# Sharing the gate-weight one-hot products between the Vector engine and GpSimd, with the first transposed-block subtraction issued earlier

A Trainium2 kernel in raw Bass, reviewed for correctness before it was run.

## The reference

~~~python
import numpy as np
import jax
import jax.numpy as jnp
def _softmax(x, axis=-1):
    return jax.nn.softmax(x, axis=axis)
def _gelu(x):
    return jax.nn.gelu(x, approximate=True)
def _silu(x):
    return jax.nn.silu(x)
def _sigmoid(x):
    return jax.nn.sigmoid(x)
def _layernorm(x, axis=-1, eps=1e-05):
    m = jnp.mean(x, axis=axis, keepdims=True)
    v = jnp.var(x, axis=axis, keepdims=True)
    return (x - m) / jnp.sqrt(v + eps)
def _scatter_add(tgt, idx, src, axis=0):
    return tgt.at[idx].add(src)
def _segment_sum(src, seg, n):
    return jax.ops.segment_sum(src, seg, n)
kernel_name = 'mk_xattn_ffn_d1_seqx_r4_89651b'
def setup_inputs(seed: int=0):
    np.random.seed(seed)
    _w = jnp.asarray
    def _rec_inputs():
        import jax
        import jax.numpy as jnp
        _rk = jax.random.key(seed)
        x = -0.0003929 + 0.9999 * jax.random.normal(jax.random.fold_in(_rk, 1), (4, 512, 256), jnp.float32)
        _lenS = 512 - jax.random.randint(jax.random.fold_in(_rk, 7), (4,), 0, max(1, 512 // 4) + 1, jnp.int32)
        _lenS2 = 512 - jax.random.randint(jax.random.fold_in(_rk, 8), (4,), 0, max(1, 512 // 4) + 1, jnp.int32)
        _ctx_1024P = jax.random.normal(jax.random.fold_in(_rk, 11), (4, 16, 256), jnp.float32)
        _ctx_1024c = jax.random.dirichlet(jax.random.fold_in(_rk, 511), 0.3 * jnp.ones((16,), jnp.float32), (4, 512))
        _ctx_1024t = jnp.einsum('bsk,bkd->bsd', _ctx_1024c, _ctx_1024P)
        _ctx_1024t = _ctx_1024t * jax.lax.rsqrt(jnp.mean(jnp.square(_ctx_1024t)) + 1e-12) * 0.953939
        ctx_1024 = 2.81802e-05 + 1.00001 * (_ctx_1024t + 0.3 * jax.random.normal(jax.random.fold_in(_rk, 611), (4, 512, 256), jnp.float32))
        return (x, ctx_1024)
    x, ctx_1024 = _rec_inputs()
    def _L0_xattn_setup():
        import jax, jax.numpy as jnp
        import numpy as np
        D_MODEL = 256
        N_HEADS = 16
        TOP_K = 3
        key = jax.random.key(seed)
        ks = jax.random.split(key, 12)
        B, L = (4, 1024)
        s = 0.02
        inp = {'q': jax.random.normal(ks[0], (B, L, D_MODEL), jnp.float32), 'k': jax.random.normal(ks[1], (B, L, D_MODEL), jnp.float32), 'v': jax.random.normal(ks[2], (B, L, D_MODEL), jnp.float32), 'Wq': jax.random.normal(ks[3], (D_MODEL, D_MODEL), jnp.float32) * s, 'bq': jax.random.normal(ks[4], (D_MODEL,), jnp.float32) * s, 'Wk': jax.random.normal(ks[5], (D_MODEL, D_MODEL), jnp.float32) * s, 'bk': jax.random.normal(ks[6], (D_MODEL,), jnp.float32) * s, 'Wv': jax.random.normal(ks[7], (D_MODEL, D_MODEL), jnp.float32) * s, 'bv': jax.random.normal(ks[8], (D_MODEL,), jnp.float32) * s, 'Wo': jax.random.normal(ks[9], (D_MODEL, D_MODEL), jnp.float32) * s, 'bo': jax.random.normal(ks[10], (D_MODEL,), jnp.float32) * s}
        return inp
    _L0_xattn_all = _L0_xattn_setup()
    _L0_xattn_in = {k: v for k, v in _L0_xattn_all.items() if k in ('Wq', 'bq', 'Wk', 'bk', 'Wv', 'bv', 'Wo', 'bo')}
    del _L0_xattn_all
    def _L0_ffn_setup():
        import jax, jax.numpy as jnp
        import numpy as np
        E, TOP_K, D, H = (8, 2, 256, 512)
        B, S = (2, 512)
        key = jax.random.key(seed)
        ks = jax.random.split(key, 10)
        s = 0.02
        return {'x': jax.random.normal(ks[0], (B, S, D), dtype=jnp.float32), 'gate_w': jax.random.normal(ks[1], (E, D), dtype=jnp.float32) * s, 'gate_b': jnp.zeros((E,), dtype=jnp.float32), 'w0': jax.random.normal(ks[2], (E, H, D), dtype=jnp.float32) * s, 'b0': jnp.zeros((E, H), dtype=jnp.float32), 'w1': jax.random.normal(ks[3], (E, H, D), dtype=jnp.float32) * s, 'b1': jnp.zeros((E, H), dtype=jnp.float32), 'w2': jax.random.normal(ks[4], (E, D, H), dtype=jnp.float32) * s, 'b2': jnp.zeros((E, D), dtype=jnp.float32)}
    _L0_ffn_all = _L0_ffn_setup()
    _L0_ffn_in = {k: v for k, v in _L0_ffn_all.items() if k in ('gate_w', 'gate_b', 'w0', 'b0', 'w1', 'b1', 'w2', 'b2')}
    del _L0_ffn_all
    return {'x': x, 'ctx_1024': ctx_1024, 'L0_xattn_Wq': _L0_xattn_in['Wq'], 'L0_xattn_bq': _L0_xattn_in['bq'], 'L0_xattn_Wk': _L0_xattn_in['Wk'], 'L0_xattn_bk': _L0_xattn_in['bk'], 'L0_xattn_Wv': _L0_xattn_in['Wv'], 'L0_xattn_bv': _L0_xattn_in['bv'], 'L0_xattn_Wo': _L0_xattn_in['Wo'], 'L0_xattn_bo': _L0_xattn_in['bo'], 'L0_ffn_gate_w': _L0_ffn_in['gate_w'], 'L0_ffn_gate_b': _L0_ffn_in['gate_b'], 'L0_ffn_w0': _L0_ffn_in['w0'], 'L0_ffn_b0': _L0_ffn_in['b0'], 'L0_ffn_w1': _L0_ffn_in['w1'], 'L0_ffn_b1': _L0_ffn_in['b1'], 'L0_ffn_w2': _L0_ffn_in['w2'], 'L0_ffn_b2': _L0_ffn_in['b2']}
def reference(x, ctx_1024, L0_xattn_Wq, L0_xattn_bq, L0_xattn_Wk, L0_xattn_bk, L0_xattn_Wv, L0_xattn_bv, L0_xattn_Wo, L0_xattn_bo, L0_ffn_gate_w, L0_ffn_gate_b, L0_ffn_w0, L0_ffn_b0, L0_ffn_w1, L0_ffn_b1, L0_ffn_w2, L0_ffn_b2):
    import jax
    import jax.numpy as jnp
    def _L0_xattn_ref(q, k, v, Wq, bq, Wk, bk, Wv, bv, Wo, bo):
        import jax, jax.numpy as jnp
        import numpy as np
        D_MODEL = 256
        N_HEADS = 16
        TOP_K = 3
        B, L, _ = q.shape
        H, D = (N_HEADS, D_MODEL // N_HEADS)
        tk = min(TOP_K, L)
        def proj(x, W, b):
            return (x @ W.T + b).reshape(B, L, H, D).transpose(0, 2, 1, 3)
        Q = proj(q, Wq, bq)
        K = proj(k, Wk, bk)
        V = proj(v, Wv, bv)
        Qf = jnp.fft.rfft(Q, axis=2)
        Kf = jnp.fft.rfft(K, axis=2)
        corr = jnp.fft.irfft(Qf * jnp.conj(Kf), n=L, axis=2)
        corr_mean = corr.mean(axis=-1)
        weights, delays = jax.lax.top_k(corr_mean, tk)
        w = jax.nn.softmax(weights, axis=-1)
        idx = (jnp.arange(L)[None, None, None, :] - delays[..., None]) % L
        rolled = jnp.take_along_axis(V[:, :, None, :, :], idx[..., None], axis=3)
        out = jnp.einsum('bhk,bhkld->bhld', w, rolled)
        out = out.transpose(0, 2, 1, 3).reshape(B, L, H * D)
        return out @ Wo.T + bo
    def _L0_ffn_ref(x, gate_w, gate_b, w0, b0, w1, b1, w2, b2):
        import jax, jax.numpy as jnp
        import numpy as np
        E, TOP_K, D, H = (8, 2, 256, 512)
        B, S = (2, 512)
        Bn, Sq, Dv = x.shape
        xt = x.reshape(-1, Dv)
        logits = xt @ gate_w.T + gate_b
        top_v, top_i = jax.lax.top_k(logits, TOP_K)
        h0 = jnp.einsum('td,ehd->eth', xt, w0) + b0[:, None, :]
        h1 = jnp.einsum('td,ehd->eth', xt, w1) + b1[:, None, :]
        act = h0 * jax.nn.silu(h1)
        out_all = jnp.einsum('eth,edh->etd', act, w2) + b2[:, None, :]
        out_te = jnp.transpose(out_all, (1, 0, 2))
        sel = jnp.take_along_axis(out_te, top_i[:, :, None], axis=1)
        w = jax.nn.softmax(top_v, axis=-1)[:, :, None]
        out = (w * sel).sum(axis=1)
        return out.reshape(Bn, Sq, Dv)
    x = x + _L0_xattn_ref(_layernorm(x, axis=-1), ctx_1024, ctx_1024, L0_xattn_Wq, L0_xattn_bq, L0_xattn_Wk, L0_xattn_bk, L0_xattn_Wv, L0_xattn_bv, L0_xattn_Wo, L0_xattn_bo)
    x = x + _L0_ffn_ref(_layernorm(x, axis=-1), L0_ffn_gate_w, L0_ffn_gate_b, L0_ffn_w0, L0_ffn_b0, L0_ffn_w1, L0_ffn_b1, L0_ffn_w2, L0_ffn_b2)
    return x
_drawn_inputs = setup_inputs
def setup_inputs(seed=0):
    import zlib
    import numpy as np
    out = dict(_drawn_inputs(seed))
    spreads = {'L0_ffn_gate_b': (0.0, 0.1),
     'L0_ffn_b0': (0.0, 0.8),
     'L0_ffn_b1': (0.0, 0.8),
     'L0_ffn_b2': (0.0, 0.1)}
    factors = {'L0_xattn_bq': 200.0,
     'L0_xattn_bk': 200.0,
     'L0_xattn_bv': 6.212,
     'L0_ffn_w0': 3.155,
     'L0_ffn_w1': 3.177,
     'L0_ffn_w2': 3.009}
    for name, (base, spread) in spreads.items():
        noise = np.random.default_rng([zlib.crc32(name.encode()), seed]).standard_normal(out[name].shape)
        drawn = base * np.exp(spread * noise) if base else spread * noise
        out[name] = jnp.asarray(drawn.astype(out[name].dtype))
    for name, factor in factors.items():
        out[name] = (out[name] * factor).astype(out[name].dtype)
    return out
~~~

## The kernel before

This version passed the check below.

Parts that the change does not touch are left out, as marked.

~~~python
from contextlib import ExitStack
import concourse.bass as bass
from concourse import mybir
P = 128
ALU = mybir.AluOpType
ACT = mybir.ActivationFunctionType
F32 = mybir.dt.float32
F32R = mybir.dt.float32r
BF16 = mybir.dt.bfloat16
I32 = mybir.dt.int32
U32 = mybir.dt.uint32
AX_X = mybir.AxisListType.X
B, L, D = 4, 512, 256
H, HD = 16, 16
E, FH = 8, 512
TOPK = 3
HALF = L // 2
DT = D // P
TILES = B * L // P
TPB = L // P
NPAIR = B * H
EPS = 1e-5
KINDS = 4
BLOCKS = (2 * B * L + E * (P - 1)) // P
RING = 3
BLOCKS_PAD = BLOCKS + 2
W01 = 2 * DT * FH
W2 = (FH // P) * D
BCOLS = 2 * FH + D
FAR = 4096.0
HOTS = 3
PAD = -3.0e38
C_FWD = 0
C_INV = C_FWD + 3 * 256
C_TABS = C_INV + KINDS * 256
C_ID = 0
C_IND = C_ID + P
C_TRI = C_IND + 16
C_ONE = C_TRI + P
C_IOTA = C_ONE + P
C_PART = C_IOTA + P
C_THR = C_PART + 1
C_TILE = C_THR + TILES
C_ROW = C_TILE + TILES
C_END = C_ROW + 1
def build(nc, x, ctx_in, wqkvo, bqk, bvo, gate_w, gate_b, w_01, w_2, b_ffn, tabs, const, out):
    with ExitStack() as ctx:
        def sem(name):
            return ctx.enter_context(nc.semaphore(name))
        KB16 = TILES * D * 4
        AT_WH, AT_WL, AT_W2 = 0, E * W01 * 4, 2 * E * W01 * 4
        AT_C, AT_F = AT_WH + E * W01 * 2, AT_WH + E * W01 * 2 + KB16
        AT_D, AT_E = AT_WL + E * W01 * 2, AT_WL + E * W01 * 2 + KB16
        AT_XS, AT_G = AT_W2, AT_W2 + KB16
        AT_B = AT_W2 + E * W2 * 4
        AT_TABS = AT_B + TILES * D * 4
        AT_WATT = AT_TABS + C_TABS * 4
        AT_RT = AT_WATT + 4 * DT * D * 4
        AT_BHOT = AT_RT + 12 * TILES * E * 4
        AT_CST = AT_BHOT + RING * P * 4
        AT_SMALL = (AT_CST + C_END * 4 + 31) // 32 * 32
# ... lines 62 to 108 left out
        HALF_E = DT * FH
        EARLY = 4
        EXPERTS = [*range(EARLY), 5, 4, 6, 7]
        HALVES = [2 * e + m for e in EXPERTS for m in range(2)]
        N_EARLY, N_MID = 2 * EARLY, 2 * EARLY + 2
# ... lines 114 to 130 left out
        W_ = L + 8
# ... lines 132 to 164 left out
        pairs_b = small("pairs_b", [P, TILES * E], BF16)
        g_part = small("g_part", [P, HOTS, 2 * TILES], BF16)
        g_rest = small("g_rest", [P, 2 * TILES])
        NS = 2 * TILES
        hots = at("hots", AT_B, [P, NS * (P + HOTS * BLOCKS)], BF16)
        pos_hot = hots[:, 0:NS * P].rearrange("p (n s) -> p n s", s=P)
        blk_hot = hots[:, NS * P:].rearrange("p (v n s) -> p v n s", v=HOTS, s=BLOCKS)
        eb_t = at("eb_t", AT_WATT + 4096, [P, BLOCKS_PAD * E])[:, :]
        eb = small("eb", [P, BLOCKS_PAD])
# ... lines 174 to 178 left out
        GT = 4
        gate_t = at("gate_t", AT_WATT, [P, GT * 2 * D])[:, :].rearrange("p (n c t) -> p n c t", n=GT, c=DT * 2)
        bias_raw = buf_g[0:64, 1024:1024 + BCOLS]
        bias_hi = at("bias_hi", AT_G + 4 * (1024 + BCOLS), [64, BCOLS], F32R)
        sil = [at(f"sil{n}", o, [P, FH])[:, :]
               for n, o in enumerate((AT_RT + W2 * 4, AT_WATT + 2 * RING * D * 4, AT_B))]
        act_hi = at("act_hi", AT_B + RING * FH * 4, [P, FH // P, P], F32R)
        act_lo = at("act_lo", AT_B + (RING + 1) * FH * 4, [P, FH // P, P], F32R)
        w2_hi = at("w2_hi", AT_B + (RING + 2) * FH * 4, [P, W2], F32R)
        w2_lo = at("w2_lo", AT_RT, [P, W2], F32R)
        w2_hi_last = at("w2_hi_last", AT_B + FH * 4, [P, W2], F32R)
        w2_lo_last = wl[:, 0:W2]
        xg = [at(f"xg{n}", AT_WATT + n * D * 4, [P, D])[:, :] for n in range(RING)]
        yb = [at(f"yb{n}", AT_WATT + (RING + n) * D * 4, [P, D])[:, :] for n in range(RING)]
        f_bias = at("f_bias", AT_TABS, [P, BCOLS], F32R)
        xt_hi = at("xt_hi", AT_TABS + BCOLS * 4, [P, DT, P], F32R)
        xt_lo = at("xt_lo", AT_TABS + (BCOLS + D) * 4, [P, DT, P], F32R)
        bhot = [at(f"bhot{n}", AT_BHOT + n * P * 4, [P, P], F32R) for n in range(RING)]
        xn2_dram = nc.dram_tensor("xn2_dram", [B * L, D], F32).ap()
        out_rows = out.rearrange("b l d -> (b l) d")
        ps = [ctx.enter_context(nc.psum_tensor(f"ps{n}", [P, 512], F32)) for n in range(8)]
        lg_t = [at(f"lg_t{n}", o, [E, 2 * P])[:, :] for n, o in enumerate((AT_RT + 10 * TILES * E * 4, AT_BHOT))]
        gate_bank = [ps[n] for n in (0, 1, 3, 4)]
        logit_bank = [ps[2], ps[5]]
        s_fzero, s_xn2v = sem("s_fzero"), sem("s_xn2v")
        s_fwd, s_inv, s_zeros = sem("s_fwd"), sem("s_inv"), sem("s_zeros")
        s_wk = sem("s_wk")
        s_cst, s_watt, s_small, s_fb = sem("s_cst"), sem("s_watt"), sem("s_small"), sem("s_fb")
        s_x = [sem(f"s_xin{b}") for b in range(B)]
        s_c = [sem(f"s_cin{b}") for b in range(B)]
        s_uvc0, s_uvc, s_uvx = sem("s_uvc0"), sem("s_uvc"), sem("s_uvx")
        s_xn, s_xbo = sem("s_xn"), sem("s_xbo")
        s_var, s_sd = sem("s_var"), sem("s_sd")
        s_fill, s_evac = sem("s_fill"), sem("s_evac")
        s_bias = sem("s_bias")
        s_prod, s_heads, s_pt = sem("s_prod"), sem("s_heads"), sem("s_pt")
        s_corr, s_ceo = sem("s_corr"), sem("s_ceo")
        s_neg, s_exp, s_wuv = sem("s_neg"), sem("s_exp"), sem("s_wuv")
        s_wtr, s_wt, s_wsp, s_wse, s_wtab = sem("s_wtr"), sem("s_wt"), sem("s_wsp"), sem("s_wse"), sem("s_wtab")
        s_yre, s_yim, s_yim0, s_vb = sem("s_yre"), sem("s_yim"), sem("s_yim0"), sem("s_vb")
        s_z, s_zc, s_zt, s_o, s_x1 = sem("s_z"), sem("s_zc"), sem("s_zt"), sem("s_o"), sem("s_x1")
        s_xn2, s_gt, s_gtc, s_lg = sem("s_xn2"), sem("s_gt"), sem("s_gtc"), sem("s_lg")
        s_lgr, s_lgc, s_bhi = sem("s_lgr"), sem("s_lgc"), sem("s_bhi")
        s_m12, s_rexp, s_hot = sem("s_m12"), sem("s_rexp"), sem("s_hot")
        s_count, s_rank = sem("s_count"), sem("s_rank")
        s_rowd, s_outd = sem("s_rowd"), sem("s_outd")
        s_slot, s_idxp, s_idx = sem("s_slot"), sem("s_idxp"), sem("s_idx")
        s_fbias, s_blkhot, s_tilehot, s_parthot = sem("s_fbias"), sem("s_blkhot"), sem("s_tilehot"), sem("s_parthot")
        s_eb = sem("s_eb")
        s_gparts, s_gp, s_gs = sem("s_gparts"), sem("s_gp"), sem("s_gs")
        v_step, p_step = sem("v_step"), sem("p_step")
        s_raw = [sem(f"s_raw{e}") for e in range(E)]
        s_hi, s_lo, s_w2, s_xth = sem("s_hi"), sem("s_lo"), sem("s_w2"), sem("s_xth")
        s_rstd, s_warm, s_used, s_zt2 = sem("s_rstd"), sem("s_warm"), sem("s_used"), sem("s_zt2")
        s_xg = [sem(f"s_xg{n}") for n in range(RING)]
        s_xtp, s_xtc, s_bh = sem("s_xtp"), sem("s_xtc"), sem("s_bh")
        s_h1, s_h0, s_sil, s_act = sem("s_h1"), sem("s_h0"), sem("s_sil"), sem("s_act")
        s_w2h, s_w2l, s_atp, s_ath, s_atl = sem("s_w2h"), sem("s_w2l"), sem("s_atp"), sem("s_ath"), sem("s_atl")
        s_yp, s_yb = sem("s_yp"), sem("s_yb")
        s_sc = sem("s_sc")
        block = ctx.enter_context(nc.Block())
        def chain(eng, step):
            n = [0]
            def link(ins):
                n[0] += 1
                ins.then_inc(step, 1)
                eng.wait_ge(step, n[0])
            return link
        def fold(op, link, src, uv, b, done):
            lo, hi = src[:, b * TPB:b * TPB + 2, :], src[:, b * TPB + 2:b * TPB + 4, :]
            op(uv[:, b, 1], lo, hi, ALU.subtract).then_inc(done, 1)
            link(op(lo, lo, hi, ALU.add))
            op(uv[:, b, 0, 0], lo[:, 0], lo[:, 1], ALU.add).then_inc(done, 1)
            op(uv[:, b, 0, 1], lo[:, 0], lo[:, 1], ALU.subtract).then_inc(done, 1)
        ORDER = [("c", b, i) for b in range(B) for i in range(DT)]
        STEPS = [("k", 0), ("x", 0), ("k", 1), ("x", 1), ("q", 0), ("k", 2), ("x", 2), ("q", 1),
                 ("x", 3), ("q", 2), ("k", 3), ("q", 3)]
        ORDER += [(kind, b, i) for kind, b in STEPS for i in range(DT)]
        N_QK = len(ORDER)
        ORDER += [("v", b, i) for b in range(B) for i in range(2)]
        def until(kind, b):
            return max(n for n, f in enumerate(ORDER) if f[:2] == (kind, b)) + 1
        V_AHEAD = 2
        FILL_BANKS = [ps[n] for n in (0, 1, 2, 3, 6, 7)]
        NB = len(FILL_BANKS)
        FILLS = len(ORDER)
        @block.sync
        def _(sp):
            cv = ctx_in.rearrange("b (a p) d -> b p a d", p=P)
            xv = x.rearrange("b (a p) d -> b p a d", p=P)
            for b in range(B + 1):
                if b < B:
                    sp.dma_start(cs[:, b * TPB:(b + 1) * TPB, :], cv[b]).then_inc(s_c[b], 16)
                if b:
                    sp.dma_start(xs[:, (b - 1) * TPB:b * TPB, :], xv[b - 1]).then_inc(s_x[b - 1], 16)
                if b == 2:
                    sp.dma_start(w_att[:, 1].rearrange("p c j -> p (c j)"), wqkvo[1]).then_inc(s_wk, 16)
            sp.dma_start(w_att[:, 0].rearrange("p c j -> p (c j)"), wqkvo[0]).then_inc(s_watt, 16)
            sp.dma_start(w_att[:, 2:4].rearrange("p n c j -> p n (c j)"),
                         wqkvo[2:4].rearrange("n p m -> p n m")).then_inc(s_watt, 16)
            sp.dma_start(cst[:, :], const).then_inc(s_cst, 16)
# ... lines 280 to 309 left out
            sp.dma_start(w2[:, E * W2 // 2:].rearrange("p (e w) -> p e w", w=W2),
                         w_2[E // 2:E].rearrange("e p w -> p e w")).then_inc(s_w2, 16)
        @block.gpsimd
        def _(pool):
            link = chain(pool, p_step)
            def split_lo(k):
                pool.wait_ge(s_hi, k + 1)
                c = slice(HALVES[k] * HALF_E, (HALVES[k] + 1) * HALF_E)
                nc.gpsimd.tensor_tensor(wl[:, c], raw_w[:, c], wh[:, c].bitcast(F32), ALU.subtract).then_inc(s_lo, 1)
            for b in range(2, B):
                pool.wait_ge(s_c[b], 16)
                fold(nc.gpsimd.tensor_tensor, link, cs, uv_c, b, s_uvc)
            pool.wait_ge(s_small, 16 * 5)
            nc.gpsimd.tensor_scalar(qk_bias[:, :, :], qk_bias[:, :, :], float(L), None, ALU.mult).then_inc(s_bias, 1)
            nc.gpsimd.tensor_scalar(v_bias[:, :], v_bias[:, :], float(L), None, ALU.mult).then_inc(s_bias, 1)
            for k in range(N_EARLY):
                split_lo(k)
            pool.wait_ge(s_xn, B)
            for t in range(TILES):
                nc.gpsimd.tensor_tensor(xs[:, t, :], xs[:, t, :], o_bias[:, :], ALU.add).then_inc(s_xbo, 1)
            def y_im(b):
                pool.wait_ge(s_vb, b + 1)
                v = v_spec[:, b].rearrange("p (o r) (h e) -> p o r h e", o=2, e=HD)
                w = w_spec[:, :, b * H:(b + 1) * H].rearrange("p (o r) h -> p o r h", o=2)
                wim = w[:, :, 1, :].unsqueeze(3).broadcast_to([P, 2, H, HD])
                wre2 = w_re2[:, :, b * H:(b + 1) * H].unsqueeze(3).broadcast_to([P, 2, H, HD])
                t3 = y_tmp[2].rearrange("p (o h e) -> p o h e", o=2, e=HD)
                t4 = y_tmp[3].rearrange("p (o h e) -> p o h e", o=2, e=HD)
                yim = y_spec[b % 2].rearrange("p (o r) (h e) -> p o r h e", o=2, e=HD)[:, :, 1]
                halves = range(2) if b else range(1)
                for o in halves:
                    if b == 1 and o == 1:
                        pool.wait_ge(s_yim0, 1)
                    nc.gpsimd.tensor_tensor(t3[:, o], v[:, o, 0], wim[:, o], ALU.mult)
                    ins = nc.gpsimd.tensor_tensor(t4[:, o], v[:, o, 1], wre2[:, o], ALU.mult)
                link(ins)
                if b >= 2:
                    pool.wait_ge(s_z, DT * (b - 1))
                for o in halves:
                    nc.gpsimd.tensor_tensor(yim[:, o], t3[:, o], t4[:, o], ALU.add).then_inc(s_yim, 1)
                pool.wait_ge(s_yim, 2 * b + 1)
            def z_second(b):
                for jt in range(DT):
                    n = b * DT + jt
                    pool.wait_ge(s_zc, n + 1)
                    z = z_tmp[n % 4]
                    nc.gpsimd.tensor_tensor(zt[:, jt, b, HALF:L], z[:, 0:HALF], z[:, HALF:L],
                                            ALU.subtract).then_inc(s_zt2, 1)
            pool.wait_ge(s_wtab, 1)
            y_im(0)
            for b in range(B):
                if b + 1 < B:
                    y_im(b + 1)
                z_second(b)
            for k in range(N_EARLY, 2 * E):
                split_lo(k)
                if k == N_MID:
                    pool.wait_ge(s_bhi, 1)
                    pool.wait_ge(s_lo, k + 1)
                    nc.gpsimd.tensor_tensor(f_bias[32:32 + E, :], bias_raw[32:32 + E, :],
                                            bias_hi[32:32 + E, :].bitcast(F32), ALU.subtract).then_inc(s_fbias, 1)
                    pool.wait_ge(s_fbias, 2)
            pool.wait_ge(s_blkhot, 1)
            for k in range(2):
                sl = slice(k * TILES, (k + 1) * TILES)
                nc.gpsimd.tensor_tensor(blk_hot[:, 1, sl], blk_hot[:, 2, sl],
                                        tile_b[:, :].unsqueeze(2).broadcast_to([P, TILES, BLOCKS]),
                                        ALU.mult).then_inc(s_tilehot, 1)
            def gather(i):
                nc.gpsimd.indirect_dma_start(
                    out=xg[i % RING], out_offset=None, in_=xn2_dram,
                    in_offset=bass.IndirectOffsetOnAxis(idx[:, 0, i:i + 1], axis=0)).then_inc(s_xg[i % RING], 16)
            pool.wait_ge(s_idx, 1)
            pool.wait_ge(s_rowd, 16 * B)
            for i in range(RING):
                gather(i)
            pool.wait_ge(s_xtp, 1)
            gather(RING)
            pool.wait_ge(s_outd, 16 * B)
            pool.wait_ge(s_idx, 2)
            for i in range(BLOCKS):
                if i + RING + 1 < BLOCKS:
                    pool.wait_ge(s_xtp, i + 2)
                    gather(i + RING + 1)
                pool.wait_ge(s_yb, i + 1)
                if i:
                    pool.wait_ge(s_sc, 16 * i)
                nc.gpsimd.indirect_dma_start(
                    out=out_rows, out_offset=bass.IndirectOffsetOnAxis(idx[:, 1, i:i + 1], axis=0),
                    in_=yb[i % RING], in_offset=None, bounds_check=B * L - 1, oob_is_err=False,
                    compute_op=ALU.add).then_inc(s_sc, 16)
            pool.wait_ge(s_sc, 16 * BLOCKS)
        @block.scalar
        def _(act):
            act.dma_start(tab[:, 0:C_INV], tabs[:, 0:C_INV]).then_inc(s_fwd, 16)
            act.dma_start(qk_bias[:, :, :].rearrange("p n c -> p (n c)"), bqk).then_inc(s_small, 16)
            act.dma_start(v_bias[:, :], bvo[0:1, :]).then_inc(s_small, 16)
            act.dma_start(o_bias[:, :], bvo[1:2, :].broadcast_to([P, D])).then_inc(s_small, 16)
            act.dma_start(gw[:, :, :], gate_w.rearrange("(c p) e -> p c e", p=P)).then_inc(s_small, 16)
            act.dma_start(gb[:, :], gate_b.broadcast_to([P, E])).then_inc(s_small, 16)
            def copy(o, i):
                return nc.scalar.activation(o, i, ACT.Copy)
            def split_hi(k):
                act.wait_ge(s_raw[HALVES[k] // 2], 16)
                c = slice(HALVES[k] * HALF_E, (HALVES[k] + 1) * HALF_E)
                copy(wh[:, c], raw_w[:, c]).then_inc(s_hi, 1)
            def root(n):
                act.wait_ge(s_var, n + 1)
                b = n % B
                nc.scalar.activation(sd[:, b * TPB:(b + 1) * TPB], var[:, b * TPB:(b + 1) * TPB],
                                     ACT.Sqrt).then_inc(s_sd, 1)
            def norm(n, src, dst, done, tiles=TPB):
                b = n % B
                act.wait_ge(s_rstd, n + 1)
                for t in range(b * TPB, b * TPB + tiles):
                    ins = nc.scalar.activation(dst[:, t, 0:D], src[:, t, :], ACT.Identity,
                                               scale=rstd[:, t:t + 1], bias=nmr[:, t:t + 1])
                ins.then_inc(done, 1)
            def evacuate(n):
                act.wait_ge(s_fill, n + 1)
                bank = FILL_BANKS[n % NB]
                kind, b, i = ORDER[n]
                if kind == "c":
                    dst = c_spec[:, i, b, :]
                elif kind == "x":
                    if b == 0 and i == 0:
                        act.wait_ge(s_uvc0, 6)
                        act.wait_ge(s_uvc, 3 * (B - 2))
                    dst = x_spec[:, i, b, :]
# ... lines 439 to 544 left out
            act.wait_ge(s_blkhot, 1)
            nc.scalar.activation(blk_hot[:, 0], blk_hot[:, 2], ACT.Copy, scale=part_no).then_inc(s_parthot, 1)
            def xt_out(i):
                act.wait_ge(s_xtp, i + 1)
# ... lines 549 to 593 left out
        def _(dve):
# ... lines 595 to 697 left out
            def y_re(b):
# ... lines 699 to 704 left out
                for o in range(2):
                    wre = w[:, o, 0, :].unsqueeze(2).broadcast_to([P, H, HD])
                    wim = w[:, o, 1, :].unsqueeze(2).broadcast_to([P, H, HD])
                    tt(t1[:, o], v[:, o, 0], wre, ALU.mult)
                    ins = tt(t2[:, o], v[:, o, 1], wim, ALU.mult)
# ... lines 710 to 714 left out
                if b == 0:
                    t3, t4 = (y_tmp[n].rearrange("p (o h e) -> p o h e", o=2, e=HD)[:, 1] for n in (2, 3))
                    tt(t3, v[:, 1, 0], w[:, 1, 1, :].unsqueeze(2).broadcast_to([P, H, HD]), ALU.mult)
                    link(tt(t4, v[:, 1, 1], w_re2[:, 1, 0:H].unsqueeze(2).broadcast_to([P, H, HD]), ALU.mult))
                    yim = y_spec[0].rearrange("p (o r) (h e) -> p o r h e", o=2, e=HD)[:, 1, 1]
                    tt(yim, t3, t4, ALU.add).then_inc(s_yim0, 1)
# ... lines 721 to 741 left out
            value_bias(3)
            e_row = iota[:, 0:E].unsqueeze(2).broadcast_to([P, E, E])
            e_col = iota[:, 0:E].unsqueeze(1).broadcast_to([P, E, E])
            tt(up_to[:, 0:E, :], e_row, e_col, ALU.is_gt)
            tt(up_to[:, E:2 * E, :], e_row, e_col, ALU.is_ge)
# ... lines 747 to 783 left out
            def bias_hot(i, n):
                ts(bhot[n][:, :], ones, e_hot[:, bass.ds(i, 1)], None, ALU.mult).then_inc(s_bh, 1)
            def xt_low(i):
                dve.wait_ge(s_xth, i + 1)
                tt(xt_lo[:, :, :].rearrange("p c t -> p (c t)"), ps[4][:, 0:D],
# ... lines 789 to 807 left out
            def over_e(a):
                return a.unsqueeze(2).broadcast_to([P, TILES, E])
            def over_t(a):
                return a.unsqueeze(1).broadcast_to([P, TILES, E])
            dve.wait_ge(s_lg, TILES // 2)
            link(tt(te(lg), te(ps[6][:, 0:TILES * E]), over_t(gb[:, :]), ALU.add))
# ... lines 814 to 829 left out
            dve.wait_ge(s_count, 1)
            n_e = ps[6][:, 0:E]
            nb3 = nbt[:, :].rearrange("p (e t) -> p e t", e=E)
            link(tt(nb3, n_e.unsqueeze(2).broadcast_to([P, E, TILES]),
                    thresholds.unsqueeze(1).broadcast_to([P, E, TILES]), ALU.is_gt))
            link(nc.vector.tensor_reduce(r8[:, 0, :], nb3, AX_X, ALU.add))
            link(tt(up_to_sum[:, :, :], up_to[:, :, :],
                    r8[:, 0, :].unsqueeze(1).broadcast_to([P, 2 * E, E]), ALU.mult))
            link(nc.vector.tensor_reduce(r8[:, 1:3, :].rearrange("p k e -> p (k e)"), up_to_sum[:, :, :],
                                         AX_X, ALU.add))
            starts, ends = r8[:, 1, :], r8[:, 2, :]
            dve.wait_ge(s_rank, 1)
            link(nc.vector.scalar_tensor_tensor(out=te(rank), in0=over_t(starts), scalar=float(P),
                                                in1=te(ps[3][:, 0:P]), op0=ALU.mult, op1=ALU.add))
            link(tt(rt[:, 8:10, :], rt[:, 2:4, :], rank.unsqueeze(1).broadcast_to([P, 2, TILES * E]), ALU.mult))
            link(nc.vector.tensor_reduce(slot_f[:, :], rt[:, 8:10, :].rearrange("p k (t e) -> p (k t) e", e=E),
                                         AX_X, ALU.add))
            link(nc.vector.tensor_copy(slot_i[:, 0, :], slot_f[:, :]))
            nc.vector.tensor_single_scalar(slot_i[:, 1, :], slot_i[:, 0, :], 7, ALU.arith_shift_right)
            link(nc.vector.tensor_single_scalar(slot_i[:, 2, :], slot_i[:, 0, :], P - 1, ALU.bitwise_and))
            link(nc.vector.tensor_copy(slot_b[:, :, :], slot_i[:, 1:3, :]))
            dve.wait_ge(s_rowd, 16 * B)
            hot = blk_hot[:, 2]
            tt(hot, slot_b[:, 0, :].unsqueeze(2).broadcast_to([P, NS, BLOCKS]),
               iota_b[:, 0:BLOCKS].unsqueeze(1).broadcast_to([P, NS, BLOCKS]), ALU.is_equal).then_inc(s_blkhot, 1)
            for k in range(2):
                sl = slice(k * TILES, (k + 1) * TILES)
                tt(pos_hot[:, sl, :], slot_b[:, 1, sl].unsqueeze(2).broadcast_to([P, TILES, P]),
                   iota_b[:, :].unsqueeze(1).broadcast_to([P, TILES, P]), ALU.is_equal).then_inc(s_slot, 1)
            eb3 = eb_t.rearrange("p (n e) -> p n e", e=E)
            link(tt(eb3, ends.unsqueeze(1).broadcast_to([P, BLOCKS_PAD, E]),
                    iota[:, 0:BLOCKS_PAD].unsqueeze(2).broadcast_to([P, BLOCKS_PAD, E]), ALU.is_le))
            nc.vector.memset(idx[:, :, BLOCKS:BLOCKS_PAD], 0)
            nc.vector.memset(slot_gate[:, BLOCKS:BLOCKS_PAD], 0)
            dve.wait_ge(s_idxp, 1)
            nc.vector.tensor_copy(idx_f[:, 2, :], ps[3][:, 0:BLOCKS])
            link(ts(idx_f[:, 0, :], ps[3][:, BLOCKS:2 * BLOCKS], float(P), -float(P), ALU.mult, ALU.add))
            link(tt(idx_f[:, 0, :], idx_f[:, 0, :], idx_f[:, 2, :], ALU.add))
            ts(idx[:, 0, 0:BLOCKS], idx_f[:, 0, :], 0.0, None, ALU.max).then_inc(s_idx, 1)
            link(ts(idx_f[:, 1, :], idx_f[:, 0, :], 0.0, FAR, ALU.is_lt, ALU.mult))
            tt(idx[:, 1, 0:BLOCKS], idx_f[:, 1, :], idx_f[:, 0, :], ALU.add).then_inc(s_idx, 1)
            link(nc.vector.tensor_reduce(eb[:, :], eb3, AX_X, ALU.add))
            link(ts(eb[:, :], eb[:, :], float(E - 1), None, ALU.min))
            nc.vector.tensor_copy(eb_i[:, :], eb[:, :]).then_inc(s_eb, 1)
            ts(e_hot[:, :], eb[:, :], bias_row, None, ALU.is_equal).then_inc(s_eb, 1)
            dve.wait_ge(s_eb, 2)
            link(nc.vector.tensor_copy(g_part[:, 0, :], r16[:, 5:7, :].rearrange("p k t -> p (k t)")))
            link(tt(g_rest[:, :], r16[:, 5:7, :].rearrange("p k t -> p (k t)"), g_part[:, 0, :], ALU.subtract))
            link(nc.vector.tensor_copy(g_part[:, 1, :], g_rest[:, :]))
            link(tt(g_rest[:, :], g_rest[:, :], g_part[:, 1, :], ALU.subtract))
            link(nc.vector.tensor_copy(g_part[:, 2, :], g_rest[:, :]))
            def gate_part(v):
                tt(blk_hot[:, v], hot, g_part[:, v, :].unsqueeze(2).broadcast_to([P, NS, BLOCKS]),
                   ALU.mult).then_inc(s_gparts, 1)
            bias_hot(0, 0)
            bias_hot(1, 1)
            gate_part(0)
            xt_low(0)
            gate_part(1)
            gate_part(2)
            gate(0, 0)
            xt_low(1)
            dve.wait_ge(s_gp, 1)
            nc.vector.tensor_reduce(slot_gate[:, 0:BLOCKS],
                                    ps[3][:, 0:HOTS * BLOCKS].rearrange("p (v s) -> p s v", v=HOTS),
                                    AX_X, ALU.add).then_inc(s_gs, 1)
            w2_low(0)
            def step(i, n, ahead=RING):
                act_low(i)
                if ahead > 1:
                    gate(i + 1, (n + 1) % RING)
                if ahead > 2:
                    bias_hot(i + 2, (n + 2) % RING)
                    xt_low(i + 2)
                if ahead > 1:
                    w2_low(i + 1)
            with dve.Fori(0, BLOCKS - RING, RING) as i0:
                for n in range(RING):
                    step(i0 + n, n)
            for n in range(RING):
                step(BLOCKS - RING + n, n, ahead=RING - n)
        @block.tensor
        def _(pe):
            mm = nc.tensor.matmul
            fills = [0]
            def fill_start():
                if fills[0] >= NB:
                    pe.wait_ge(s_evac, fills[0] - NB + 1)
                bank = FILL_BANKS[fills[0] % NB]
                fills[0] += 1
                return bank
            def spectra(b, uv, ready, n):
                for dt in range(DT):
                    bank = fill_start()
                    pe.wait_ge(ready, 3 * n + 1)
                    for c in range(2):
                        mm(bank[:, 256:512], uv[:, b, 1, c, dt * P:(dt + 1) * P], fwd_odd[:, c, :],
                           start=(c == 0), stop=(c == 1))
                    pe.wait_ge(ready, 3 * n + 3)
                    even = bank[:, 0:256].rearrange("p (r g f) -> p r g f", r=2, g=2)
                    for g in range(2):
                        ins = mm(even[:, :, g, :], uv[:, b, 0, g, dt * P:(dt + 1) * P], fwd_even[:, :, g, :],
                                 start=True, stop=True)
                    ins.then_inc(s_fill, 1)
            def project(b, w, spec):
                for jt in range(DT):
                    bank = fill_start()
                    for dt in range(DT):
                        ins = mm(bank[:, :], w[:, dt, jt * P:(jt + 1) * P], spec[:, dt, b, :],
# ... lines 939 to 1082 left out
                    if n == 0:
                        pe.wait_ge(s_x1, 7)
                    pe.wait_ge(s_lgc, n + 1)
                    for t in range(2):
                        ins = nc.tensor.transpose(ps[6][:, (2 * n + t) * E:(2 * n + t + 1) * E],
                                                  lg_t[n % 2][:, t * P:(t + 1) * P], ident[0:E, 0:E])
                    ins.then_inc(s_lg, 1)
            pe.wait_ge(s_zc, DT * B)
            pe.wait_ge(s_small, 16 * 5)
            rows_across(0, 1, 2)
            logits(0)
            rows_across(3)
            logits(1)
            rows_across(4)
            logits(2)
            rows_across(5)
            logits(3)
            logits_back(0, 1)
            rows_across(6, 7)
            logits(4)
            logits_back(2, 3)
            logits(5)
            logits_back(4)
            logits(6)
            logits_back(5)
            logits(7)
            logits_back(6, 7)
            keep_warm(4, ps[7])
            pe.wait_ge(s_hot, 1)
            for t in range(TILES):
                ins = mm(ps[6][:, 0:E], ones_b[:, :], pairs_b[:, t * E:(t + 1) * E], start=(t == 0),
                         stop=(t == TILES - 1))
            ins.then_inc(s_count, 1)
            mm(ps[3][:, 0:P], before_b[:, :], pairs_b[:, :], start=True, stop=False)
            for t in range(1, TILES):
                ins = mm(ps[3][:, t * E:P], ones_b[:, :], pairs_b[:, 0:P - t * E], start=False,
                         stop=(t == TILES - 1))
            ins.then_inc(s_rank, 1)
            pe.wait_ge(s_blkhot, 1)
            keep_warm(2, ps[7])
            for n in range(NS):
                if n % TILES == 0:
                    pe.wait_ge(s_slot, 1 + n // TILES)
                    pe.wait_ge(s_parthot, 1)
                    pe.wait_ge(s_tilehot, 1 + n // TILES)
                ins = mm(ps[3][:, 0:2 * BLOCKS], pos_hot[:, n, :], blk_hot[:, 0:2, n, :],
                         start=(n == 0), stop=(n == NS - 1))
            ins.then_inc(s_idxp, 1)
            def slot_gates():
                pe.wait_ge(s_gparts, HOTS)
                for n in range(NS):
                    ins = mm(ps[3][:, 0:HOTS * BLOCKS], pos_hot[:, n, :], blk_hot[:, :, n, :],
                             start=(n == 0), stop=(n == NS - 1))
                ins.then_inc(s_gp, 1)
            def xt_in(i, n, rows):
                pe.wait_ge(s_xg[n], rows)
                if not (isinstance(i, int) and i == 0):
                    pe.wait_ge(s_xtc, i)
                for c in range(DT):
                    ins = nc.tensor.transpose(ps[4][:, c * P:(c + 1) * P], xg[n][:, c * P:(c + 1) * P], ident)
                ins.then_inc(s_xtp, 1)
            def hidden(half, n, bank, e, done):
                mm(bank[:, :], bhot[n][:, :], f_bias[:, half * FH:(half + 1) * FH], start=True, stop=False)
                for c in range(DT):
                    cols = bass.ds(e * W01 + (half * DT + c) * FH, FH)
                    mm(bank[:, :], xt_hi[:, c, :], wl[:, cols], start=False, stop=False)
                    mm(bank[:, :], xt_hi[:, c, :], wh[:, cols], start=False, stop=False)
                    ins = mm(bank[:, :], xt_lo[:, c, :], wh[:, cols], start=False, stop=(c == DT - 1))
                ins.then_inc(done, 1)
            def act_in(i, n):
                pe.wait_ge(s_act, i + 1)
                for c in range(FH // P):
                    ins = nc.tensor.transpose(ps[5][:, c * P:(c + 1) * P], sil[n][:, c * P:(c + 1) * P], ident)
                ins.then_inc(s_atp, 1)
            def y_in(i, n):
                if not (isinstance(i, int) and i == 0):
                    pe.wait_ge(s_yb, i)
                mm(ps[6][:, 0:D], bhot[n][:, :], f_bias[:, 2 * FH:BCOLS], start=True, stop=False)
                if isinstance(i, int) and i == BLOCKS - 1:
                    pe.wait_ge(s_ath, BLOCKS)
                    pe.wait_ge(s_w2l, BLOCKS)
                    for c in range(FH // P):
                        cols = slice(c * D, (c + 1) * D)
                        mm(ps[6][:, 0:D], act_hi[:, c, :], w2_lo_last[:, cols], start=False, stop=False)
                        mm(ps[6][:, 0:D], act_hi[:, c, :], w2_hi_last[:, cols], start=False, stop=False)
                    pe.wait_ge(s_atl, BLOCKS)
                    for c in range(FH // P):
                        ins = mm(ps[6][:, 0:D], act_lo[:, c, :], w2_hi_last[:, c * D:(c + 1) * D], start=False,
                                 stop=(c == FH // P - 1))
                    ins.then_inc(s_yp, 1)
                    return
                pe.wait_ge(s_atl, i + 1)
                pe.wait_ge(s_w2l, i + 1)
                for c in range(FH // P):
                    cols = slice(c * D, (c + 1) * D)
                    mm(ps[6][:, 0:D], act_hi[:, c, :], w2_lo[:, cols], start=False, stop=False)
                    mm(ps[6][:, 0:D], act_hi[:, c, :], w2_hi[:, cols], start=False, stop=False)
                    ins = mm(ps[6][:, 0:D], act_lo[:, c, :], w2_hi[:, cols], start=False, stop=(c == FH // P - 1))
                ins.then_inc(s_yp, 1)
            def expert(i):
                return pe.value_load(eb_i[0:1, bass.ds(i, 1)], min_val=0, max_val=E - 1)
# ... lines 1184 to 1220 left out
_OUTS = [((B, L, D), "float32")]
# ... lines 1222 to 1252 left out
def kernel(**inputs):
# ... lines 1254 to 1274 left out
    for name, arr in arrays.items():
        arr = _np.ascontiguousarray(arr)
        feed[f"in_{name}"] = arr
        args.append(nc.dram_tensor(f"in_{name}", arr.shape, _mybir.dt.from_np(arr.dtype), kind="ExternalInput").ap())
    for i, (shape, dtype) in enumerate(_OUTS):
        args.append(nc.dram_tensor(f"out_{i}", shape, _mybir.dt.from_np(_np.dtype(dtype)), kind="ExternalOutput").ap())
# ... lines 1281 to 1284 left out
~~~

## The change

Before the expert loop, the gate values are split into three bf16 parts and multiplied into the block one-hot, so that a matmul can scatter exact gates to their slots. The change gives half of the second product (the first `TILES` rows of `blk_hot[:, 1]`) to GpSimd, which is otherwise waiting at that point. Two new semaphores order it: `s_gsplit` announces the split gate parts and `s_gpool` announces the GpSimd product. `xt_low(0)` moves ahead of the products so that the Tensor engine can start the first expert block sooner.

~~~diff
--- before.py
+++ after.py
@@ -225,8 +225,9 @@
         s_slot, s_idxp, s_idx = sem("s_slot"), sem("s_idxp"), sem("s_idx")
         s_fbias, s_blkhot, s_tilehot, s_parthot = sem("s_fbias"), sem("s_blkhot"), sem("s_tilehot"), sem("s_parthot")
         s_eb = sem("s_eb")
         s_gparts, s_gp, s_gs = sem("s_gparts"), sem("s_gp"), sem("s_gs")
+        s_gsplit, s_gpool = sem("s_gsplit"), sem("s_gpool")
         v_step, p_step = sem("v_step"), sem("p_step")
         s_raw = [sem(f"s_raw{e}") for e in range(E)]
         s_hi, s_lo, s_w2, s_xth = sem("s_hi"), sem("s_lo"), sem("s_w2"), sem("s_xth")
         s_rstd, s_warm, s_used, s_zt2 = sem("s_rstd"), sem("s_warm"), sem("s_used"), sem("s_zt2")
@@ -384,8 +385,12 @@
             for i in range(RING):
                 gather(i)
             pool.wait_ge(s_xtp, 1)
             gather(RING)
+            pool.wait_ge(s_gsplit, 1)
+            nc.gpsimd.tensor_tensor(blk_hot[:, 1, 0:TILES], blk_hot[:, 2, 0:TILES],
+                                    g_part[:, 1, 0:TILES].unsqueeze(2).broadcast_to([P, TILES, BLOCKS]),
+                                    ALU.mult).then_inc(s_gpool, 1)
             pool.wait_ge(s_outd, 16 * B)
             pool.wait_ge(s_idx, 2)
             for i in range(BLOCKS):
                 if i + RING + 1 < BLOCKS:
@@ -876,17 +881,20 @@
             link(nc.vector.tensor_copy(g_part[:, 0, :], r16[:, 5:7, :].rearrange("p k t -> p (k t)")))
             link(tt(g_rest[:, :], r16[:, 5:7, :].rearrange("p k t -> p (k t)"), g_part[:, 0, :], ALU.subtract))
             link(nc.vector.tensor_copy(g_part[:, 1, :], g_rest[:, :]))
             link(tt(g_rest[:, :], g_rest[:, :], g_part[:, 1, :], ALU.subtract))
-            link(nc.vector.tensor_copy(g_part[:, 2, :], g_rest[:, :]))
-            def gate_part(v):
-                tt(blk_hot[:, v], hot, g_part[:, v, :].unsqueeze(2).broadcast_to([P, NS, BLOCKS]),
+            nc.vector.tensor_copy(g_part[:, 2, :], g_rest[:, :]).then_inc(s_gsplit, 1)
+            dve.wait_ge(s_gsplit, 1)
+            def gate_part(v, first=0):
+                tt(blk_hot[:, v, first:], hot[:, first:],
+                   g_part[:, v, first:].unsqueeze(2).broadcast_to([P, NS - first, BLOCKS]),
                    ALU.mult).then_inc(s_gparts, 1)
             bias_hot(0, 0)
             bias_hot(1, 1)
+            xt_low(0)
             gate_part(0)
-            xt_low(0)
-            gate_part(1)
+            gate_part(1, first=TILES)
+            dve.wait_ge(s_gpool, 1)
             gate_part(2)
             gate(0, 0)
             xt_low(1)
             dve.wait_ge(s_gp, 1)
@@ -1129,8 +1137,9 @@
                          start=(n == 0), stop=(n == NS - 1))
             ins.then_inc(s_idxp, 1)
             def slot_gates():
                 pe.wait_ge(s_gparts, HOTS)
+                pe.wait_ge(s_gpool, 1)
                 for n in range(NS):
                     ins = mm(ps[3][:, 0:HOTS * BLOCKS], pos_hot[:, n, :], blk_hot[:, :, n, :],
                              start=(n == 0), stop=(n == NS - 1))
                 ins.then_inc(s_gp, 1)
~~~

## The check

The check is the build for the chip, then a run in the instruction-level simulator with its race detector on. The run must end, and the outputs must be finite and agree with the reference within bounds. The ways it can end:

A. it passes
B. a data race: two accesses to the same memory (SBUF, PSUM or DRAM) that nothing orders, a PSUM bank conflict among them
C. a semaphore race: a wait that different increments can meet, or an increment or clear that is not ordered with a wait and can change what the wait sees
D. deadlock or hang: instructions wait on each other for ever, whether the build finds the cycle, the simulator stops, or the run times out
E. NaN or inf turns up in an output or on the way
F. wrong values: finite, but they differ from the reference by more than the check allows
G. a read of memory that was never written or still holds another tile's data, or an access out of bounds
H. the build refuses the kernel: no space, an operand or instruction that the hardware rules do not allow, or a check of the builder such as low-precision accumulation
I. the chip stops the program with an error

## The review, before the run

**In-place overwrite of `hot`.** This is the riskiest buffer. `hot` is `blk_hot[:, 2]`, and `gate_part(2)` overwrites it. GpSimd now reads `blk_hot[:, 2, 0:TILES]`. DVE executes `dve.wait_ge(s_gpool, 1)` directly before `gate_part(2)`, and `s_gpool` rises when the GpSimd product completes. The products before it read `hot` on DVE itself, as they did before. Safe.

**Inputs of the GpSimd product.** `hot` was written by the DVE instruction that raises `s_blkhot`, and Pool waited `s_blkhot` before its tile products. `g_part[:, 1, :]` is written by a linked copy, so DVE has waited for its completion. DVE later issues the `g_part[:, 2, :]` copy that raises `s_gsplit`, and Pool waits for that. Safe.

**Output of the GpSimd product.** `blk_hot[:, 1, 0:TILES]` held the tile product, which PE reads in the index matmul.
- That matmul raises `s_idxp`. DVE waits for it before raising `s_idx` and `s_gsplit`, and Pool waits for both, so the write after read is ordered.
- The earlier Pool write is ordered through `s_tilehot`, PE, `s_idxp` and DVE.

**The two halves.** `NS` is 32, `TILES` 16 and `BLOCKS` 39. Pool writes rows 0–15 and `gate_part(1, first=TILES)` writes rows 16–31. From `AT_B`, `blk_hot[:, 1]` spans bytes 10688–13184 and the seam is at 11936. The ranges are disjoint and together cover everything.

**Reader.** `slot_gates` waits `s_gparts >= HOTS` and `s_gpool >= 1`. `gate_part` is still called three times, so `s_gparts` reaches exactly 3. The DVE wait on `s_gpool` before the third increment already implies the second wait.

**Overlays.** `w2_hi` lies at bytes 10240–14336 from `AT_B`, over the region Pool now touches, and `act_lo` lies over `blk_hot[:, 0]`. PE reads all of `blk_hot` before `s_gp`, so the overlay writers already had to follow `s_gp`. `s_gp` now also implies that Pool has finished. `w2_low(0)` still follows `dve.wait_ge(s_gp, 1)`. The ACT writer is in a part not shown, and this is the place that deserves the least trust. It would matter only if that code followed `s_gparts` rather than `s_gp`, which would already have raced with PE's reads.

**Deadlock.** The new cycle to test runs DVE → `s_gpool` → Pool → `s_xtp >= 1` → PE.
- PE's `xt_in(0)` needs `s_xg[0]` from gather 0, which is issued before the new code.
- The old DVE order had `xt_low(0)` before `gate_part(1)` and `gate_part(2)`. `slot_gates` needed all three products, so `xt_in(0)` must already precede `slot_gates` on PE.
- Pool therefore passes `s_xtp`, issues `gather(RING)` and waits for `s_gsplit`.
- DVE raises `s_gsplit` before `xt_low(0)` and without any later Pool action.
- The old waits on `s_outd` and `s_idx >= 2` come after the new product and cannot hold it.
- Moving `gate_part(0)` behind `xt_low(0)` could matter only to a waiter on `s_gparts >= 1`. The visible waiter asks for `HOTS`.

**Semaphores.** Each new semaphore has one increment and waits of value 1 (`s_gsplit` in Pool and DVE, `s_gpool` in DVE and PE), so no other increment can meet them. `link` counts its own calls, so dropping one link keeps `v_step` consistent. The visible declarations come to about 113 semaphores.

**DVE read after write.** `gate_part(2)` reads `g_part[:, 2]`. `dve.wait_ge(s_gsplit, 1)` replaces the removed link and covers it.

**`xt_low(0)` earlier.** It keeps its own `s_xth` wait, and `gate_part(0)` gave it no ordering. `xt_lo` lies in the `AT_TABS` area, away from `hots`.

**Shapes and numerics.** All operands of the GpSimd product are `[P, 16, 39]`, bf16 and in SBUF, with the same broadcast form as the existing tile product. `first=0` reproduces the old access patterns. Multiplying a 0/1 value by a bf16 value is exact, so the engine makes no difference. Sharing the SBUF port with DVE costs time only.

Chances: A 94, B 2, C 0.5, D 1.5, E 0.3, F 0.7, G 0.3, H 0.6, I 0.1.

Forecast: A.

## The result

The version failed with a data race.

~~~text
RaceCondition: Single-core race (core 0)
WRITE(hots_97) without proper synchronization with prior op READ(hots_97) which is DVE instruction #343, but this WRITE is only synchronized with DVE instructions through #338.
Prior Instruction I-1760 : DVE TensorTensor out=[dt.bfloat16@hots_97_set+5968:[[7840, 128], [1, 624]]] in=[dt.bfloat16@hots_97_set+7216:[[7840, 128], [1, 624]], dt.bfloat16@g_part_95_set+48:[[96, 128], [1, 16], [0, 39]]] op=AluOpType.mult  update:S[s_gparts]++1
Current Instruction I-1762 : DVE TensorTensor wait:S[s_gpool]>=1 out=[dt.bfloat16@hots_97_set+6592:[[7840, 128], [1, 1248]]] in=[dt.bfloat16@hots_97_set+6592:[[7840, 128], [1, 1248]], dt.bfloat16@g_part_95_set+64:[[96, 128], [1, 32], [0, 39]]] op=AluOpType.mult  update:S[s_gparts]++1
~~~

## The repair

A later version passed the same check. Against the failing version:

~~~diff
--- before.py
+++ after.py
@@ -887,18 +887,19 @@
             def gate_part(v, first=0):
                 tt(blk_hot[:, v, first:], hot[:, first:],
                    g_part[:, v, first:].unsqueeze(2).broadcast_to([P, NS - first, BLOCKS]),
                    ALU.mult).then_inc(s_gparts, 1)
             bias_hot(0, 0)
             bias_hot(1, 1)
             xt_low(0)
             gate_part(0)
             gate_part(1, first=TILES)
+            dve.wait_ge(s_gparts, 2)
             dve.wait_ge(s_gpool, 1)
             gate_part(2)
             gate(0, 0)
             xt_low(1)
             dve.wait_ge(s_gp, 1)
             nc.vector.tensor_reduce(slot_gate[:, 0:BLOCKS],
                                     ps[3][:, 0:HOTS * BLOCKS].rearrange("p (v s) -> p s v", v=HOTS),
                                     AX_X, ALU.add).then_inc(s_gs, 1)
             w2_low(0)
~~~

## Why

**The fault.** `gate_part(1, first=TILES)` and `gate_part(2)` both run on the Vector engine, and no wait on the first one's completion stands between them. The first reads the upper half of `hot`. The second overwrites all of `hot`, because `hot = blk_hot[:, 2]` is also the output of `gate_part(2)`.

**The addresses.** A partition of `hots` has 32·(128 + 3·39) = 7840 elements, and `blk_hot` begins at 32·128 = 4096. Each of its three parts holds 32·39 = 1248 elements.
- Part 1 begins at 5344, and its upper half at 5344 + 16·39 = 5968.
- Part 2, which is `hot`, begins at 6592, and its upper half at 7216.

The prior instruction writes +5968 and reads +7216 for 624 elements, so it is `gate_part(1, first=TILES)`. The current instruction reads and writes +6592 for 1248 elements, so it is `gate_part(2)`. They share elements 7216 to 7839.

**The waits.** The only wait between the two is `dve.wait_ge(s_gpool, 1)`. The Pool product behind `s_gpool` waits for `s_gsplit`, which the copy into `g_part[:, 2, :]` raises. `dve.wait_ge(s_gsplit, 1)` reaches the same copy. After it come `bias_hot` twice, `xt_low(0)`, `gate_part(0)` and `gate_part(1, first=TILES)`. If `xt_low(0)` is one instruction, these are #339 to #343 after a copy at #338. That matches "only synchronized with DVE instructions through #338".

So `s_gpool` protects Pool's read of the lower half and says nothing about the engine's own read of the upper half.

**Why the earlier version passed.** There too `gate_part(1)` was followed directly by `gate_part(2)` with no wait. Its read covered exactly the elements the next instruction wrote, +6592 for 1248, in the same order. The likeliest reading is that the checker lets a later instruction of one engine overwrite what an earlier one read when the two patterns are the same. `first=TILES` changed the read to a 624-element pattern with another start, and the allowance no longer applied.

`fold` agrees with this reading. Its subtraction reads `lo`, and the next operation writes `lo` under the same pattern with no wait between. It is still an inference: the checker's rule is not printed, and the new `s_gpool` wait is a second difference at that place. A run with the full-range `gate_part(1)`, the wait kept and the Pool product sent to a spare buffer, so that the two do not write the same rows, would separate the two (not run).

**The repair.** Its one added line, `dve.wait_ge(s_gparts, 2)`, removes the fault. Before that point `s_gparts` has exactly two increments, from `gate_part(0)` and `gate_part(1, first=TILES)`. The value 2 therefore means that both Vector products that read `hot` before the overwrite have completed. The third increment comes from `gate_part(2)` itself, so the Tensor engine's wait for `HOTS` is unchanged.

This is real completion ordering, so it cures the fault and does not merely quiet the check. It also covers the read in `gate_part(0)`, which the message does not name. The repair has no unrelated lines.

## On a chip

Harm on a chip is not established. The Trainium skill's page "VectorE: DVE Perf Modes" measures stale read-after-write between consecutive Vector instructions without a semaphore, but shows no case of a later write overtaking an earlier instruction's reads. The PSUM page calls the Vector queue strict FIFO, so a wrong value here is doubtful, and no run above settles it.

## The review in hindsight

The step that went wrong is in the paragraph on the in-place overwrite of `hot`: "The products before it read `hot` on DVE itself, as they did before. Safe." Two things went unchecked there: that program order on one engine is enough for an overwrite, and that the reads were the same as before.

They were not the same. `hot[:, first:]` with `first=TILES` reads 624 elements from +7216, while `gate_part(2)` writes 1248 from +6592. The review worked out the seam between the halves of `blk_hot[:, 1]` and noted that `first=0` keeps the old patterns, but did not ask what `first=TILES` does to the read of `hot`.

Listing the waits between the last Vector read of `hot` and its overwrite would have shown the gap. The only one is on `s_gpool`, whose cause goes back, on the Vector engine, to the `s_gsplit` copy, before either Vector product. The review's paragraph on same-engine order, "DVE read after write", covers `g_part[:, 2]` alone. B was given 2.

## What to carry to other kernels

When part of an engine's work moves to another engine, check the overwrite of a shared buffer against every reader, including the earlier instructions of the writing engine itself. The new cross-engine semaphore proves that its producer has completed and that what the producer waited for had happened; it need not cover instructions that the waiting engine issued after that. A same-engine overwrite that passed while both instructions used one access pattern must be examined again when a slice changes one of them. Where the earlier instructions already raise a semaphore, as `s_gparts` does here, a wait on their count is a candidate; check that no other increment can meet it and that it counts every earlier reader.
